# A change to a kernel

A Trainium2 kernel in raw Bass. Each change is traced through the code before it is run; then its result is given, and at the end why.

## The inputs

From the reference program:

~~~python
kernel_name = 'mk_recurrent_d1_jaxref_r2_1e5ea2'
~~~

The reference program's inputs, by name, type and shape:

~~~text
L0_attn_x: float32 [16, 1024, 512]
L0_attn_W_el: float32 [512, 24]
L0_attn_b_el: float32 [24]
L0_attn_W_le: float32 [24, 512]
L0_attn_b_le: float32 [512]
L0_ffn_router_w: float32 [8, 512]
L0_ffn_expert_weights: float32 [8, 512, 512]
~~~

## The kernel

This version passes the check below. Parts that the changes do not touch are left out, as marked.

~~~python
import math
from contextlib import ExitStack
import numpy as np
import concourse.bass as bass
from concourse import mybir
F32 = mybir.dt.float32
F16 = mybir.dt.float16
I32 = mybir.dt.int32
BF16 = mybir.dt.bfloat16
ALU = mybir.AluOpType
ACT = mybir.ActivationFunctionType
AXX = mybir.AxisListType.X
RMAX = bass.bass_isa.ReduceOp.max
P = 128
HALVES = 2
GOLAY_N, GOLAY_R = 24, 12
XS = 1024.0
CS = 16384.0
WS = 16384.0
EPS = 1e-5
INFO_W = 64
GT = 4
U = 4
BLOCKS = (2, 4, 8, 16, 32)
def fourier_constants(E):
    H = E // 2
    n = np.arange(H)
# ... lines 28 to 37 left out
    C = E // P
# ... lines 39 to 45 left out
def pair_path(NE):
    path = []
    for head in (0, *range(NE - 1, 1, -1)):
        path += [(head, b) for b in range(1, NE if head == 0 else head)]
    return path
def routing_constants(NE, cap, TB):
# ... lines 52 to 58 left out
    carry = np.tile(np.arange(TB) > 0, len(path))
# ... lines 60 to 64 left out
def build(nc, x_in, W_el, b_el, W_le, b_le, router_w, experts, consts, out):
    B, S, E = x_in.shape
    NE = experts.shape[0]
    N = B * S
    T = N // P
    C = E // P
    H = E // 2
    CH = H // P
    Q = H // 2
    TB = U * GT
    R = T // TB
    assert R == NE and Q == P
    NL = NE + GOLAY_N
    LH = 2
    NQ = NE * (NE - 1) // 2
    PATH = pair_path(NE)
    EXPERT_ORDER = (*range(1, NE), 0)
    DIFF_AT = (6, 1, 3, 4, 5, 0, 2, 7)
    LOW_AT = {1: 4, 2: 5, 3: 6, 9: 7}
    FIRST_TOKEN = (R - 1) * P * TB - 1
    NX = NQ
    NT = NX + T
    assert NX % U == 0 and T % U == 0 and T == P
    XR = NX // U
    MR = NT // U
    TROWS = NQ * T + 2 * P
    FILLS = 3
# ... lines 92 to 94 left out
    info_dram = nc.dram_tensor("token_info", (N, INFO_W), F32, kind="Internal").ap()
    info_tiles = info_dram.rearrange("(i k p q) w -> p i k (q w)", p=P, k=U, q=GT)
    pair_tokens = nc.dram_tensor("pair_tokens", (TROWS, P), I32, kind="Internal").ap()
    pair_slots = pair_tokens.rearrange("r (c o) -> (r c) o", o=1)
    extra_dram = nc.dram_tensor("extra_sums", (NX, P, E), F32, kind="Internal").ap()
    ctx = ExitStack()
    with ctx:
        def sb(name, shape, dt=F32):
            return ctx.enter_context(nc.sbuf_tensor(name, shape, dt))
        def sem(name):
            return ctx.enter_context(nc.semaphore(name))
# ... lines 106 to 110 left out
        CW = NE + 4 * NQ + NQ * TB + P + 2 + NQ + P
# ... lines 112 to 121 left out
        avg = sb("avg", [P, P])
        norm2 = sb("norm2", [P, NE])
        norm_all = sb("norm_all", [P, NE])
        wscale = sb("wscale", [P, NE, 2])
        unscale = sb("unscale", [P, NE])
        bel = sb("bel", [P, GOLAY_N])
        info = sb("info", [P, TB, INFO_W])
        lat = sb("lat", [P, NL, TB])
        latT = sb("latT", [P, 2, GT * P])
        st6 = sb("st6", [P, TB, 6])
        dev = sb("dev", [P, 4, TB])
        mean2 = sb("mean2", [P, 2, TB])
        rt1 = sb("rt1", [P, 4, TB])
        minus2r = sb("minus2r", [P, TB])
        rsc = sb("rsc", [P, 5, NE, TB])
        rsm = sb("rsm", [P, 15, TB])
        bits = sb("bits", [P, GOLAY_N, TB], F16)
# ... lines 139 to 171 left out
        inf2 = sb("inf2", [P, U, INFO_W])
        psum = ctx.enter_context(nc.psum_tensor("banks", [P, 8, 512], F32))
# ... lines 174 to 213 left out
        (m1, m2, _, _, zs, d2, e2, p1, p2, den, w1, w2, nlow, nhigh, slotf) = (rsm[:, i] for i in range(15))
        oh12, ux12 = marks[:, 2:4], rsc[:, 3:5]
        p12, w12 = (rsm[:, i:i + 2] for i in (7, 10))
        tokTl = latT[:, 0, 2 * P:3 * P]
        tokTf = latT[:, 0, 0:2 * P].rearrange("p (h t) -> p h t", h=2)
        to_tile = latT[:, 1, 0:2 * NT].rearrange("p (h t) -> p h t", h=2)
        onehot = xT4[:, :, :, :].rearrange("p b c n -> p (b c n)")[:, 0:T * 2 * NE].rearrange(
            "p (t s e) -> p t s e", s=2, e=NE)
        info_bits = info[:, :, 16:64].bitcast(BF16).rearrange("p t (g c) -> p t g c", g=3)
        def two(t, i):
            return t[:, i:i + 2 * E].rearrange("p (s e) -> p s e", s=2)
        def two16(t, i):
            return t[:, i:i + E].bitcast(F16).rearrange("p (s e) -> p s e", s=2)
        x2 = xb[:, 0:U * E].rearrange("p (s e) -> p s e", s=U)
        raw2, uv2, o2, ysb2, s2, sg2 = (two(xb, U * E + 2 * E * i) for i in range(6))
        yp2 = raw2[:, :, H:E]
        z2, t2, g2 = (two(arena, 2 * E * i) for i in range(3))
        NB = 2 * C + 1
        HB = NB * P // 2
# ... lines 233 to 237 left out
        bits2 = [t[:, 2 * E:2 * E + 96].bitcast(BF16) for t in parts[0:2]]
# ... lines 239 to 250 left out
        v["mv"] = v["mv"].rearrange("p (r k) -> p r k", r=2)
        def sems(names):
            return [sem(x) for x in names.split()]
        ld_x01, ld_cst, ld_small, ld_router = sems("ld_x01 ld_cst ld_small ld_router")
# ... lines 255 to 262 left out
        norm_ready, norm_red, norm_root, wsc_ready, wpm_ready, whi_ready, wsum_ready, wlo_ready = sems(
            "norm_ready norm_red norm_root wsc_ready wpm_ready whi_ready wsum_ready wlo_ready")
        sort_init, iota_ready = sems("sort_init iota_ready")
        t1_done, t1_copied, mm1_done, latT_copied, back_done, lat_copied = sems(
            "t1_done t1_copied mm1_done latT_copied back_done lat_copied")
        stats_ready, aggr_ready, var_ready, sd_ready, newton, rstd_ready = sems(
            "stats_ready aggr_ready var_ready sd_ready newton rstd_ready")
        route_a, route_c, route_d, dx_ready, exp_ready, corr_ready, bits_copied = sems(
            "route_a route_c route_d dx_ready exp_ready corr_ready bits_copied")
        pairs_ready, rank_mm, slot_ready, info_ready, info_stored = sems(
            "pairs_ready rank_mm slot_ready info_ready info_stored")
        scattered = [sem(f"scattered{b}") for b in range(2)]
        o_seen = sem("o_seen")
        last_marks, last_mm = sems("last_marks last_mm")
        wdiff_ready, wadd_ready = sems("wdiff_ready wadd_ready")
        rows_ready, rows_loaded, rows_float, exps_mm, toks_mm, diag_ready, spread_mm, tiles_ready = sems(
            "rows_ready rows_loaded rows_float exps_mm toks_mm diag_ready spread_mm tiles_ready")
        ld_x2 = [sem(f"ld_x2_{i}") for i in range(U)]
        ld_e = [sem(f"ld_e{i}") for i in range(U)]
        stored = [sem(f"stored{i}") for i in range(2)]
# ... lines 283 to 289 left out
        bits_in, pad_ready, e_done, t_ready, z_ready, g_ready, y_done, y_copied, s_ready, sg_ready, o_ready = sems(
            "bits_in pad_ready e_done t_ready z_ready g_ready y_done y_copied s_ready sg_ready o_ready")
        yp_ready = sem("yp_ready")
        TURN = (0, 1, 3, 5)
        NORM_ROOT_AT = (R - 2, U - 1)
        block = ctx.enter_context(nc.Block())
        def after(eng, s, v):
            if isinstance(v, int) and v <= 0:
                return
            eng.wait_ge(s, v)
        def rounds(step):
            for i in range(R):
                for k in range(U):
                    step(i, k, last=(i == R - 1))
        def turned_early(i, k):
            return i == 0 and k == 0
        def main_rounds(eng, step):
            for k in range(U):
                step(XR, k)
            with eng.Fori(XR + 1, MR - 1) as i:
                for k in range(U):
                    step(i, k)
            for k in range(U):
                step(MR - 1, k, last=True)
        def first_main(i):
            return isinstance(i, int) and i == XR
        def extra(i):
            return isinstance(i, int) and i < XR
        def ring(i, k):
            return (i * U + k) % 4 if extra(i) else k % 2
        def turns_before(i, k):
            return 16 * ((i - XR) * (U // 2) + k // 2)
        def parts_free(eng, i, k):
            if extra(i) or (first_main(i) and k < 2):
                after(eng, uvT_done, i * U + k - 3)
            else:
                eng.wait_ge(turned[k % 2], turns_before(i, k))
        def at(i, k, ahead):
            return i + (k + ahead) // U, (k + ahead) % U
        @block.sync
        def _(sp):
            def load(i, k):
                after(sp, t1_done, GT * ((i - 1) * U + k + 1))
                after(sp, stats_ready, (i - 1) * U + k + 1)
                sp.dma_start(xbuf[:, k], x_tiles[:, i, k]).then_inc(ld_x[k], 16)
            def load_expert(e):
                if e == LH:
                    sp.wait_ge(pool_halves, 1)
                after(sp, wpm_ready, e - LH)
                after(sp, norm_ready, e - LH + 1)
                sp.dma_start(raw[:, e % LH], experts[e].rearrange("(c p) o -> p c o", p=P)).then_inc(ld_w[e % LH], 16)
# ... lines 341 to 348 left out
            for g in range(3):
                sp.dma_start(wle[32 * g:32 * g + GOLAY_N, :], W_le).then_inc(ld_small, 16)
                sp.dma_start(wle[32 * g + GOLAY_N:32 * g + GOLAY_N + 1, :], b_le.rearrange("(a e) -> a e", a=1)).then_inc(ld_small, 16)
            load_expert(0)
            load_expert(1)
# ... lines 354 to 370 left out
            def turn_main(i, k):
                m, b = (i - XR) * U + k, k % 2
                sp.wait_ge(split_ready, i * U + k + 1)
                sp.sem_inc(split_seen, 1)
                sp.wait_ge(bits_in, m + 1)
                sp.sem_inc(bits_seen, 1)
                if first_main(i) and k < 2:
                    sp.wait_ge(x_done, NX - 4 + k + 1)
                else:
                    sp.wait_ge(y_done, m - 1)
                sp.sem_inc(y_seen, 1)
                sp.dma_start_transpose(facing[b], parts[b]).then_inc(turned[b], 16)
            def extra_sum(i, k):
                m = (i - XR) * U + k
                if not first_main(i):
                    sp.wait_ge(t_ready, m - U + 1)
                    sp.sem_inc(sum_seen, 1)
                which = sp.value_load(tile_exp[0:1, 2, bass.ds(m, 1)], min_val=0, max_val=NX - 1)
                sp.dma_start(ebuf[:, k], extra_dram[bass.ds(which, 1)].rearrange("o p e -> p (o e)")).then_inc(ld_e[k], 16)
            def step(i, k, last=False):
                if not (last and k + 2 >= U):
                    turn_main(*at(i, k, 2))
                    extra_sum(*at(i, k, 2))
# ... lines 394 to 405 left out
        def _(pool):
            G = nc.gpsimd
            n = [0]
            def link(ins):
                n[0] += 1
                ins.then_inc(pch, 1)
                pool.wait_ge(pch, n[0])
# ... lines 413 to 420 left out
            G.tensor_copy(ident_b[:, :], ident[:, :])
            G.tensor_copy(ident_h[:, :], ident[:, :]).then_inc(ident_ready, 1)
            def token_ids(i, buf):
                G.iota(tok[:, buf, :], pattern=[[P * GT, U], [1, GT]], base=i * P * TB - FIRST_TOKEN,
                       channel_multiplier=GT).then_inc(iota_ready, 1)
            token_ids(R - 1, 1)
            link(G.memset(info[:, :, :], 0.0))
            G.memset(info_bits[:, :, :, GOLAY_N:GOLAY_N + 1], 1.0).then_inc(info_init, 1)
            def halves(e):
                w = raw[:, e % LH]
                pool.wait_ge(ld_w[e % LH], 16 * (e // LH + 1))
                G.tensor_tensor(diff[:, DIFF_AT[e]], w[:, 0:CH], w[:, CH:C], ALU.subtract).then_inc(wdiff_ready, 1)
                pool.wait_ge(wdiff_ready, 1)
                pool.wait_ge(norm_ready, e + 1)
                G.tensor_tensor(w[:, 0:CH], w[:, 0:CH], w[:, CH:C], ALU.add).then_inc(wadd_ready, 1)
                pool.wait_ge(wadd_ready, 1)
                G.tensor_tensor(quart[:, e, 0], w[:, 0], w[:, 1], ALU.add)
                G.tensor_tensor(quart[:, e, 1], w[:, 0], w[:, 1], ALU.subtract).then_inc(pool_halves, 1)
            def scatter(i, buf):
                after(pool, scattered[buf], 16 * TB * (i // 2))
                token_ids(i, buf)
                pool.wait_ge(iota_ready, i + 2)
                pool.wait_ge(slot_ready, i + 1)
                for t in range(TB):
                    pool.indirect_dma_start(
                        out=pair_slots, out_offset=bass.IndirectOffsetOnAxis(ap=slot[:, buf, t:t + 1], axis=0),
                        in_=tok[:, buf, t:t + 1], in_offset=None).then_inc(scattered[buf], 16)
# ... lines 448 to 452 left out
            for b in range(2):
                pool.wait_ge(scattered[b], 16 * TB * (R // 2 - b))
            pool.wait_ge(rows_ready, 1)
            for h in range(2):
                pool.indirect_dma_start(out=tokT[:, h], out_offset=None, in_=pair_tokens,
                                        in_offset=bass.IndirectOffsetOnAxis(ap=trow[:, h:h + 1], axis=1)).then_inc(rows_loaded, 16)
            pool.wait_ge(info_stored, 16 * R)
            def gather(k):
                tokens = bass.IndirectOffsetOnAxis(ap=gidx[:, k:k + 1], axis=0)
                pool.indirect_dma_start(out=x2[:, k], out_offset=None, in_=x_rows, in_offset=tokens,
                                        bounds_check=N - 1, oob_is_err=False).then_inc(ld_x2[k], 16)
                pool.indirect_dma_start(out=inf2[:, k], out_offset=None, in_=info_dram, in_offset=tokens,
                                        bounds_check=N - 1, oob_is_err=False).then_inc(ld_x2[k], 16)
            def scatter_out(k):
                pool.indirect_dma_start(out=out_rows, out_offset=bass.IndirectOffsetOnAxis(ap=sidx[:, k:k + 1], axis=0),
                                        in_=o2[:, k % 2], in_offset=None,
                                        bounds_check=N - 1, oob_is_err=False).then_inc(stored[k % 2], 16)
            def extra_coef(n):
                k = n % U
                pool.wait_ge(ld_x2[k], 32 * (n // U + 1))
                after(pool, x_scaled, n - U + 1)
                c = 8 + PATH[n][1]
                G.tensor_tensor(cab[:, k, 0:1], inf2[:, k, c:c + 1], tq[:, 7, n:n + 1], ALU.mult).then_inc(coef_ready, 1)
            def main_coef(i, k):
                m = (i - XR) * U + k
                pool.wait_ge(ld_x2[k], 32 * (i + 1))
                if not (first_main(i) and k < 2):
                    pool.wait_ge(coef_sum, m - 1)
                G.tensor_tensor(ctmp[:, k % 2], onehot[:, bass.ds(m, 1)].rearrange("p o s e -> p (o s) e"),
                                inf2[:, k, 8:8 + NE].unsqueeze(1).broadcast_to([P, 2, NE]), ALU.mult).then_inc(coef_mul, 1)
            def extra_prepare(n):
                if n + 1 < NX:
                    extra_coef(n + 1)
                pool.wait_ge(gidx_ready, n + U + 1)
                pool.wait_ge(split_ready, n + 1)
                pool.wait_ge(coef_ready, n + 1)
                gather(n % U)
            def step(i, k, last=False):
                m, j, b = (i - XR) * U + k, i * U + k, k % 2
                pool.wait_ge(sg_ready, m + 1)
                if not (first_main(i) and k < 2):
                    pool.wait_ge(stored[b], 16 * ((i - XR) * (U // 2) + k // 2))
                G.tensor_tensor(o2[:, b], sg2[:, b], x2[:, k], ALU.add).then_inc(o_ready, 1)
                if not (last and k + 2 >= U):
                    main_coef(*at(i, k, 2))
                pool.wait_ge(sidx_ready, m + 1)
                if not last:
                    pool.wait_ge(gidx_ready, j + U + 1)
                pool.wait_ge(o_ready, m + 1)
                pool.sem_inc(o_seen, 1)
                if not last:
                    gather(k)
                scatter_out(k)
# ... lines 506 to 519 left out
        def _(act):
            def turn_copy(i, k, q):
                t = (i * U + k) * GT + q
                act.wait_ge(t1_done, t + 1)
                if q == 0:
                    after(act, mm1_done, i * U + k - 1)
                nc.scalar.activation(xT4[:, k % 2, :, q * P:(q + 1) * P], psum[:, TURN[q]].rearrange("p (c n) -> p c n", c=C),
                                     ACT.Copy).then_inc(t1_copied, 1)
            def norm(e):
                act.wait_ge(ld_w[e % LH], 16 * (e // LH + 1))
                nc.scalar.activation(w_lo[:, e].bitcast(BF16), raw[:, e % LH], ACT.Square,
                                     accum_out=norm2[:, e:e + 1]).then_inc(norm_ready, 1)
# ... lines 532 to 555 left out
            nc.scalar.activation(wcat[:, :, 0:NE], psum[:, 4, H:H + C * NE].rearrange("p (c n) -> p c n", c=C),
                                 ACT.Copy, scale=-0.5).then_inc(m_copied, 1)
            norm(1)
            def high(e):
                nc.scalar.activation(w_hi[:, e, 0:CH], quart[:, e], ACT.Copy, scale=wscale[:, e, 1:2])
                nc.scalar.activation(w_hi[:, e, CH:C], diff[:, DIFF_AT[e]], ACT.Copy, scale=wscale[:, e, 0:1]).then_inc(whi_ready, 1)
            def latT_copy(i, k):
                g = i * U + k
                act.wait_ge(mm1_done, g + 1)
                after(act, back_done, g - 1)
                nc.scalar.activation(latT[:, k % 2], psum[:, 2], ACT.Copy).then_inc(latT_copied, 1)
            def exps(n):
                act.wait_ge(dx_ready, n + 1)
                nc.scalar.activation(ex, dl, ACT.Exp)
                nc.scalar.activation(e2, d2, ACT.Exp).then_inc(exp_ready, 1)
            def bits_copy(n):
                act.wait_ge(corr_ready, n + 1)
                after(act, info_stored, 16 * n)
                for c in range(3):
                    last = nc.scalar.activation(info_bits[:, :, c, 0:GOLAY_N], bits.rearrange("p n t -> p t n"), ACT.Copy)
                last.then_inc(bits_copied, 1)
            def info_store(n):
                act.wait_ge(info_ready, n + 1)
                act.wait_ge(bits_copied, n + 1)
                act.dma_start(info_tiles[:, n], info[:, :, :].rearrange("p (k q) w -> p k (q w)", k=U)).then_inc(info_stored, 16)
            NORM_AT = {(0, 2): 2, (1, 0): 3, (2, 0): 4, (3, 0): 5, (4, 0): 6, (5, 0): 7}
            def step1(i, k, last):
                ahead = not (last and k + 1 >= U)
                if ahead and not turned_early(i, k):
                    turn_copy(*at(i, k, 1), 0)
                    turn_copy(*at(i, k, 1), 1)
                latT_copy(i, k)
                if ahead and not turned_early(i, k):
                    turn_copy(*at(i, k, 1), 2)
                    turn_copy(*at(i, k, 1), 3)
                if i >= 2 and k == 0:
                    info_store(i - 2)
                if (i, k) in NORM_AT:
                    norm(NORM_AT[i, k])
                if i >= 1 and k == 1:
                    exps(i - 1)
                if k == 2:
                    act.wait_ge(var_ready, i + 1)
                    nc.scalar.activation(rt1[:, 1], rt1[:, 0], ACT.Sqrt).then_inc(sd_ready, 1)
                    if i >= 1:
                        bits_copy(i - 1)
                if (i, k) == NORM_ROOT_AT:
                    act.wait_ge(norm_red, 1)
                    nc.scalar.activation(norm_all[:, :], psum[:, 2, 0:NE], ACT.Sqrt, scale=float(E)).then_inc(norm_root, 1)
            act.wait_ge(info_init, 1)
            rounds(step1)
            info_store(R - 2)
# ... lines 608 to 613 left out
            for e in EXPERT_ORDER:
                high(e)
            def bits_part(i, k):
                b = k % 2
                act.wait_ge(ld_x2[k], 32 * (i + 1))
                parts_free(act, i, k)
                nc.scalar.activation(bits2[b], inf2[:, k, 16:64].bitcast(BF16), ACT.Copy).then_inc(bits_in, 1)
            def gather_index(i, k):
                nc.scalar.activation(gidx[:, k:k + 1], tile_tok[:, bass.ds(i * U + k, 1)], ACT.Copy).then_inc(gidx_ready, 1)
            def high_part(i, k):
                n, b = i * U + k, k % 2
                act.wait_ge(uv_ready, n + 1)
                parts_free(act, i, k)
                nc.scalar.activation(hi4[ring(i, k)], uv2[:, b], ACT.Copy, scale=inf2[:, k, 1:2]).then_inc(hi_ready, 1)
            def turned_copy(n):
                act.wait_ge(uvT_done, n + 1)
                after(act, x_done, n - 3)
                nc.scalar.activation(hl4[n % 4], psum[:, n % 2].bitcast(F16).rearrange("p (v c n) -> p v c n", v=2, c=C),
                                     ACT.Copy).then_inc(hl_ready, 1)
            def extra_step(n):
                k, b = n % U, n % 2
# ... lines 635 to 644 left out
                after(act, acc_ready, n - 1)
                nc.scalar.activation(t2[:, b], psum[:, 4 + k], ACT.Copy, scale=cab[:, k, 0:1]).then_inc(x_scaled, 1)
            def step(i, k, last=False):
                m, b = (i - XR) * U + k, k % 2
                if not (last and k + 2 >= U):
                    high_part(*at(i, k, 2))
                act.wait_ge(y_done, m + 1)
                if not (first_main(i) and k < 2):
                    act.wait_ge(s_ready, m - 1)
                nc.scalar.activation(ysb2[:, b, Q:E], psum[:, 2 + b, Q:E], ACT.Copy, scale=1.0 / (XS * CS)).then_inc(y_copied, 1)
                act.wait_ge(z_ready, m + 1)
                if not (first_main(i) and k < 2):
                    act.wait_ge(sg_ready, m - 1)
                nc.scalar.activation(g2[:, b], z2[:, b], ACT.Silu, bias=inf2[:, k, 2:3]).then_inc(g_ready, 1)
                if not (last and k + 2 >= U):
                    bits_part(*at(i, k, 2))
                if not first_main(i):
                    act.wait_ge(stored[b], 16 * ((i - XR - 1) * (U // 2) + k // 2 + 1))
                nc.scalar.activation(sidx[:, k:k + 1], tile_tok[:, bass.ds(i * U + k, 1)], ACT.Copy).then_inc(sidx_ready, 1)
                if not last:
                    gather_index(i + 1, k)
# ... lines 666 to 679 left out
        def _(dve):
            n = [0]
            def link(ins):
                n[0] += 1
                ins.then_inc(dch, 1)
                dve.wait_ge(dch, n[0])
            def chain(s, base):
                c = [0]
                def link_in(ins, beside=None):
                    c[0] += 1
                    ins.then_inc(s, 1)
                    if beside:
                        beside()
                    dve.wait_ge(s, base + c[0])
                return link_in
            V = nc.vector
# ... lines 696 to 785 left out
            def scales():
                dve.wait_ge(norm_root, 1)
                link(V.tensor_scalar(norm_all[:, :], norm_all[:, :], 1e-18, None, ALU.max))
                link(V.reciprocal(wscale[:, :, 0], norm_all[:, :]))
                V.tensor_scalar(unscale[:, :], norm_all[:, :], 0.5 / (XS * WS), None, ALU.mult)
                V.tensor_scalar(wscale[:, :, 1], wscale[:, :, 0], WS / 2, None, ALU.mult)
                link(V.tensor_scalar(wscale[:, :, 0], wscale[:, :, 0], WS, None, ALU.mult))
                dve.sem_inc(wsc_ready, 1)
            def low_sums(n):
                e = EXPERT_ORDER[n]
                dve.wait_ge(whi_ready, n + 1)
                V.scalar_tensor_tensor(w_lo[:, e, 0:CH], quart[:, e], wscale[:, e, 1:2], w_hi[:, e, 0:CH], ALU.mult,
                                       ALU.subtract).then_inc(wsum_ready, 1)
            def low_differences(n):
                e = EXPERT_ORDER[n]
                dve.wait_ge(wsum_ready, n + 1)
                V.scalar_tensor_tensor(w_lo[:, e, CH:C], diff[:, DIFF_AT[e]], wscale[:, e, 0:1], w_hi[:, e, CH:C], ALU.mult,
                                       ALU.subtract).then_inc(wlo_ready, 1)
            def low_parts(n):
                if n + 1 < NE:
                    low_sums(n + 1)
                low_differences(n)
            def stat(i, k, q):
                if q == 0:
                    dve.wait_ge(ld_x[k], 16 * (i + 1))
                ins = V.bn_stats(st6[:, k * GT + q], xbuf[:, k, q])
                if q == GT - 1:
                    ins.then_inc(stats_ready, 1)
            def deviations(i):
                dve.wait_ge(stats_ready, U * (i + 1))
                mean_e, sq_e, mean_o, sq_o = (st6[:, :, c] for c in (1, 2, 4, 5))
                V.tensor_tensor(dev[:, 0], mean_e, mean_o, ALU.subtract)
                V.scalar_tensor_tensor(dev[:, 1], sq_e, E * EPS, sq_o, ALU.add, ALU.add)
                V.tensor_tensor(mean2[:, i % 2], mean_e, mean_o, ALU.add).then_inc(aggr_ready, 1)
                dve.wait_ge(aggr_ready, 2 * i + 1)
                V.scalar_tensor_tensor(dev[:, 3], dev[:, 0], 0.25, dev[:, 0], ALU.mult, ALU.mult).then_inc(aggr_ready, 1)
                dve.wait_ge(aggr_ready, 2 * i + 2)
                V.scalar_tensor_tensor(rt1[:, 0], dev[:, 1], 1.0 / E, dev[:, 3], ALU.mult, ALU.add).then_inc(var_ready, 1)
            NONE = [None] * (U - 1) * GT
            def newton_steps(i):
                ve, sd, r0, rt = (rt1[:, c] for c in range(4))
                def first():
                    dve.wait_ge(sd_ready, i + 1)
                    V.reciprocal(r0, sd).then_inc(newton, 1)
                def square():
                    dve.wait_ge(newton, 3 * i + 1)
                    V.tensor_tensor(rt, r0, r0, ALU.mult).then_inc(newton, 1)
                def product():
                    dve.wait_ge(newton, 3 * i + 2)
                    V.tensor_tensor(rt, rt, ve, ALU.mult).then_inc(newton, 1)
                def final():
                    dve.wait_ge(newton, 3 * i + 3)
                    V.scalar_tensor_tensor(minus2r[:, :], rt, 3.0, r0, ALU.subtract, ALU.mult).then_inc(rstd_ready, 1)
                return [first, square, product, final, None]
            def over(a):
                return a.rearrange("p n t -> p t n")
            def each(a, m):
                return a.unsqueeze(1).broadcast_to([P, m, TB])
            def along(a, m):
                return a.unsqueeze(2).broadcast_to([P, m, TB])
            def tiles_of(i, k):
                return [lambda q=q: stat(i, k, q) for q in range(GT)]
            def choose(n, beside=NONE):
                lk = chain(route_a, 11 * n)
                dve.wait_ge(rstd_ready, n + 1)
                dve.wait_ge(back_done, U * (n + 1))
                V.tensor_tensor(lat[:, :, :], psum[:, 4, 0:TB * NL].rearrange("p (t n) -> p n t", n=NL), each(minus2r[:, :], NL),
                                ALU.mult).then_inc(lat_copied, 1)
                dve.wait_ge(lat_copied, n + 1)
                after(dve, bits_copied, n)
                V.tensor_tensor(bits[:, :, :], lat[:, NE:NL], along(bel[:, :], GOLAY_N), ALU.is_gt)
                lk(V.tensor_reduce(m1, over(lg), AXX, ALU.max), beside[0])
                V.tensor_reduce(rsm[:, 12:14], bits.rearrange("p (h n) t -> p h t n", h=2), AXX, ALU.add)
                lk(V.tensor_tensor(dl, lg, each(m1, NE), ALU.subtract), beside[1])
                V.scalar_tensor_tensor(fix, nlow, 4.0, nhigh, ALU.mult, ALU.add)
                lk(V.scalar_tensor_tensor(sc, dl, 0.0, along(ramp_h[:, :], NE), ALU.is_equal, ALU.mult), beside[2])
                V.tensor_scalar(fix, fix, 3.0, None, ALU.is_le)
                lk(V.tensor_reduce(mx1, over(sc), AXX, ALU.max), beside[3])
                V.tensor_tensor(fixadd[:, :, :], bits[:, GOLAY_R:], each(fix, GOLAY_R), ALU.mult)
                lk(V.tensor_tensor(oh1, sc, each(mx1, NE), ALU.is_equal), beside[4])
                V.tensor_tensor(bits[:, 0:GOLAY_R], bits[:, 0:GOLAY_R], fixadd[:, :, :], ALU.add).then_inc(corr_ready, 1)
                lk(V.scalar_tensor_tensor(l2, oh1, -3e38, dl, ALU.mult, ALU.add), beside[5])
                V.tensor_reduce(d2, over(l2), AXX, ALU.max).then_inc(dx_ready, 1)
                if beside[6]:
                    beside[6]()
                dve.wait_ge(dx_ready, n + 1)
                lk(V.tensor_tensor(eq, l2, each(d2, NE), ALU.is_equal), beside[7])
                lk(V.tensor_tensor(sc, eq, along(ramp_h[:, :], NE), ALU.mult), beside[8])
                lk(V.tensor_reduce(mx2, over(sc), AXX, ALU.max), beside[9])
                V.tensor_tensor(oh2, sc, each(mx2, NE), ALU.is_equal)
                V.tensor_tensor(kmin, mx1, mx2, ALU.min)
                lk(V.tensor_tensor(kmax, mx1, mx2, ALU.max), beside[10])
                lk(V.scalar_tensor_tensor(kmax, kmax, float(NE), kmin, ALU.mult, ALU.add), beside[11])
                V.tensor_tensor(pairs[:, :, :], each(kmax, NQ), along(key_h[:, :], NQ), ALU.is_equal).then_inc(pairs_ready, 1)
            def weigh(n, beside=NONE):
                lk = chain(route_c, 7 * n)
                dve.wait_ge(exp_ready, n + 1)
                V.tensor_reduce(zs, over(ex), AXX, ALU.add)
                after(dve, info_stored, 16 * n)
                V.tensor_scalar(info[:, :, 0], mean2[:, n % 2], 2.0, None, ALU.mult)
                lk(V.tensor_scalar(info[:, :, 1], minus2r[:, :], -0.5 * XS, None, ALU.mult), beside[0])
                lk(V.reciprocal(p1, zs), beside[1])
                lk(V.tensor_tensor(p2, e2, p1, ALU.mult), beside[2])
                lk(V.scalar_tensor_tensor(den, p1, 1e-6, p2, ALU.add, ALU.add), beside[3])
                lk(V.reciprocal(den, den))
                lk(V.tensor_tensor(w12, p12, each(den, 2), ALU.mult))
                V.tensor_tensor(p12, p12, w12, ALU.mult)
                lk(V.tensor_tensor(ux12, oh12, w12.unsqueeze(2).broadcast_to([P, 2, NE, TB]), ALU.mult))
                V.tensor_tensor(info[:, :, 2], p1, p2, ALU.add)
                V.tensor_tensor(info[:, :, 8:8 + NE].rearrange("p t e -> p e t"), ux12[:, 0], ux12[:, 1],
                                ALU.add).then_inc(info_ready, 1)
            def place(n, buf, earlier, beside=NONE):
                lk = chain(route_d, 5 * n)
                totals = psum[:, 7, 0:NQ * TB].rearrange("p (q t) -> p q t", q=NQ)
                within = psum[:, 6, 0:NQ * TB].rearrange("p (q t) -> p q t", q=NQ)
                dve.wait_ge(rank_mm, n + 1)
                lk(V.tensor_tensor(totals[:, :, 0], totals[:, :, 0], used[:, :], ALU.add), beside[0])
                lk(V.tensor_tensor_scan(ranks.rearrange("p q t -> p (q t)"), carry_c, psum[:, 7, 0:NQ * TB], 0.0,
                                        ALU.mult, ALU.add), beside[1])
                V.tensor_copy(used[:, :], ranks[:, :, TB - 1])
                lk(V.tensor_tensor(slots[:, :, :], within, ranks[:, :, :], ALU.add), beside[2])
                lk(V.tensor_tensor(slots[:, :, :], slots[:, :, :], pairs[:, :, :], ALU.mult), beside[3])
                lk(V.tensor_reduce(slotf, over(slots), AXX, ALU.add))
                after(dve, scattered[buf], 16 * TB * earlier)
                V.tensor_copy(slot[:, buf, :], slotf).then_inc(slot_ready, 1)
            def halves(e):
                w = raw[:, e % LH]
                dve.wait_ge(ld_w[e % LH], 16 * (e // LH + 1))
                link(V.tensor_tensor(diff[:, DIFF_AT[e]], w[:, 0:CH], w[:, CH:C], ALU.subtract))
                dve.wait_ge(norm_ready, e + 1)
                link(V.tensor_tensor(w[:, 0:CH], w[:, 0:CH], w[:, CH:C], ALU.add))
                V.tensor_tensor(quart[:, e, 0], w[:, 0], w[:, 1], ALU.add)
                V.tensor_tensor(quart[:, e, 1], w[:, 0], w[:, 1], ALU.subtract).then_inc(wpm_ready, 1)
            def step1(i, k, last):
                following = NONE if last else tiles_of(i + 1, 0)
                if i >= 1 and k == 0:
                    choose(i - 1, beside=tiles_of(i, 1) + tiles_of(i, 2) + tiles_of(i, 3))
                if (i, k) == (R - 1, 1):
                    scales()
                if k == 1:
                    if i == 0:
                        for tile in tiles_of(i, 1) + tiles_of(i, 2) + tiles_of(i, 3):
                            tile()
                    deviations(i)
                    if i + 2 < NE:
                        halves(i + 2 if i else 1)
                if i >= 1 and k == 2:
                    place(i - 1, (i - 1) % 2, (i - 1) // 2, beside=following)
                if k == 3:
                    if i >= 1:
                        weigh(i - 1, beside=newton_steps(i))
                    else:
                        for step in following:
                            step()
                        halves(2)
                        for step in newton_steps(i)[0:4]:
                            step()
            dve.wait_ge(sort_init, 1)
            dve.wait_ge(info_init, 1)
            for tile in tiles_of(0, 0):
                tile()
            rounds(step1)
            choose(R - 1)
            weigh(R - 1)
            count, end, start, tile_of, base, within, before, live, again, seen, newest, settled = (tq[:, c] for c in range(12))
# ... lines 951 to 955 left out
            V.tensor_tensor(seen, used[:, :], region_c, ALU.subtract)
            dve.wait_ge(rank_mm, R)
            link(V.tensor_reduce(newest, totals, AXX, ALU.add))
            link(V.tensor_tensor(count, seen, newest, ALU.add))
# ... lines 960 to 1036 left out
            def marks_alike():
                dve.wait_ge(exps_mm, 1)
                V.tensor_copy(tile_exp[:, :, :], psum[0:1, 2, 0:3 * P].rearrange("o (v t) -> o v t", v=3)).then_inc(tiles_ready, 1)
                dve.wait_ge(spread_mm, 1)
                V.tensor_tensor(onehot, psum[:, 3, 0:2 * P].rearrange("p (s t) -> p t s", s=2).unsqueeze(3).broadcast_to([P, T, 2, NE]),
                                iota_c[:, 0:NE].unsqueeze(1).unsqueeze(1).broadcast_to([P, T, 2, NE]),
                                ALU.is_equal).then_inc(marks_ready, 1)
            def marks_scaled():
                dve.wait_ge(marks_ready, 1)
                V.tensor_tensor(onehot, onehot, unscale[:, :].unsqueeze(1).unsqueeze(1).broadcast_to([P, T, 2, NE]),
                                ALU.mult).then_inc(marks_ready, 1)
# ... lines 1048 to 1058 left out
            def low_part(i, k):
                n, b = i * U + k, k % 2
                dve.wait_ge(hi_ready, n + 1)
                parts_free(dve, i, k)
                V.scalar_tensor_tensor(lo4[ring(i, k)], uv2[:, b], inf2[:, k, 1:2], hi4[ring(i, k)], ALU.mult,
                                       ALU.subtract).then_inc(split_ready, 1)
            def main_coef(i, k):
                m = (i - XR) * U + k
                dve.wait_ge(coef_mul, m + 1)
                if first_main(i):
                    dve.wait_ge(x_scaled, NX - U + k + 1)
                V.tensor_reduce(cab[:, k], ctmp[:, k % 2], AXX, ALU.add).then_inc(coef_sum, 1)
            def extra_step(n):
# ... lines 1072 to 1082 left out
                if n + 1 >= NX:
                    main_coef(*at(n // U, n % U, 1))
            def step(i, k, last=False):
                m, b = (i - XR) * U + k, k % 2
                early = first_main(i) and k < 2
                if early:
                    halves_of(*at(i, k, 2))
                    low_part(*at(i, k, 2))
                dve.wait_ge(ld_e[k], 16 * (i - XR + 1))
                dve.wait_ge(coef_sum, m + 1)
                dve.wait_ge(e_done, 2 * m + 1)
                V.scalar_tensor_tensor(t2[:, b], psum[:, 4 + b], cab[:, k, 0:1], ebuf[:, k], ALU.mult,
                                       ALU.add).then_inc(t_ready, 1)
                ahead = not (last and k + 2 >= U) and not early
                if ahead:
                    halves_of(*at(i, k, 2))
                dve.wait_ge(e_done, 2 * m + 2)
                if not (first_main(i) and k < 2):
                    dve.wait_ge(g_ready, m - 1)
                dve.wait_ge(t_ready, m + 1)
                V.scalar_tensor_tensor(z2[:, b], psum[:, 6 + b], cab[:, k, 1:2], t2[:, b], ALU.mult,
                                       ALU.add).then_inc(z_ready, 1)
                if ahead:
                    low_part(*at(i, k, 2))
                if not (last and k + 1 >= U):
                    main_coef(*at(i, k, 1))
                dve.wait_ge(y_copied, m + 1)
                for part, sign in enumerate((ALU.add, ALU.subtract)):
                    ins = V.scalar_tensor_tensor(yp2[:, b, part * Q:(part + 1) * Q], psum[:, 2 + b, 0:Q], 1.0 / (XS * CS),
                                                 ysb2[:, b, Q:H], ALU.mult, sign)
                ins.then_inc(yp_ready, 1)
                dve.wait_ge(yp_ready, m + 1)
                for part, sign in enumerate((ALU.add, ALU.subtract)):
                    ins = V.tensor_tensor(s2[:, b, part * H:(part + 1) * H], yp2[:, b, 0:H], ysb2[:, b, H:E], sign)
                ins.then_inc(s_ready, 1)
                if not (first_main(i) and k < 2):
                    dve.wait_ge(o_ready, m - 1)
                dve.wait_ge(g_ready, m + 1)
                dve.wait_ge(s_ready, m + 1)
                V.tensor_tensor(sg2[:, b], s2[:, b], g2[:, b], ALU.mult).then_inc(sg_ready, 1)
# ... lines 1123 to 1140 left out
        def _(pe):
# ... lines 1142 to 1147 left out
            def turn(i, k, q):
                t = (i * U + k) * GT + q
                if q == 0:
                    pe.wait_ge(ld_x[k], 16 * (i + 1))
                after(pe, t1_copied, t - GT + 1)
                for c in range(C):
                    last = nc.tensor.transpose(psum[:, TURN[q], c * P:(c + 1) * P], xbuf[:, k, q, c * P:(c + 1) * P], ident[:, :])
                last.then_inc(t1_done, 1)
# ... lines 1156 to 1181 left out
            def logits(i, k):
                g = i * U + k
                pe.wait_ge(t1_copied, GT * (g + 1))
                after(pe, latT_copied, g)
                for c in range(C):
                    last = mm(psum[:, 2], wcat[:, c], xT4[:, k % 2, c], start=(c == 0), stop=(c == C - 1))
                last.then_inc(mm1_done, 1)
            def turn_back(i, k):
                pe.wait_ge(latT_copied, i * U + k + 1)
                after(pe, lat_copied, i)
                for q in range(GT):
                    t = k * GT + q
                    last = nc.tensor.transpose(psum[:, 4, t * NL:(t + 1) * NL], latT[0:NL, k % 2, q * P:(q + 1) * P],
                                               ident[0:NL, 0:NL])
                last.then_inc(back_done, 1)
            def rank(n):
                pe.wait_ge(pairs_ready, n + 1)
                onehot = pairs.rearrange("p q t -> p (q t)")
                mm(psum[:, 6, 0:NQ * TB], nbefore[:, :], onehot, start=True, stop=True)
                mm(psum[:, 7, 0:NQ * TB], ones[:, :], onehot, start=True, stop=True).then_inc(rank_mm, 1)
            def step1(i, k, last):
                ahead = not (last and k + 1 >= U)
                nxt = at(i, k, 1)
                if ahead and not turned_early(i, k):
                    turn(*nxt, 0)
                    turn(*nxt, 1)
                logits(i, k)
                if i >= 1 and k == 2:
                    rank(i - 1)
                if ahead and not turned_early(i, k):
                    turn(*nxt, 2)
                    turn(*nxt, 3)
                turn_back(i, k)
                if (i, k) == NORM_ROOT_AT:
                    pe.wait_ge(norm_ready, NE)
                    mm(psum[:, 2, 0:NE], avg[:, :], norm2[:, :], start=True, stop=True).then_inc(norm_red, 1)
                    pe.wait_ge(norm_root, 1)
# ... lines 1219 to 1245 left out
            def turn_extra(n):
                pe.wait_ge(split_ready, n + 1)
                after(pe, hl_ready, n - 1)
                facing_bank = psum[:, n % 2].bitcast(F16).rearrange("p (v c n) -> p v c n", v=2, c=C)
                for v_, part in enumerate((hi4[n % 4], lo4[n % 4])):
                    for c in range(C):
                        last = nc.tensor.transpose(facing_bank[:, v_, c], part[:, c * P:(c + 1) * P], ident_h[:, :])
                last.then_inc(uvT_done, 1)
            def extra_step(n):
                k = n % U
                if n + 1 < NX:
                    turn_extra(n + 1)
                after(pe, x_scaled, n - U + 1)
                pe.wait_ge(hl_ready, n + 1)
                pe.wait_ge(wlo_ready, min(n + 1, NE - 1))
                expert(psum[:, 4 + k], k, PATH[n][1]).then_inc(x_done, 1)
            def step(i, k, last=False):
                m, b = (i - XR) * U + k, k % 2
                which = [pe.value_load(tile_exp[0:1, c, bass.ds(m, 1)], min_val=0, max_val=NE - 1) for c in range(2)]
                hi, lo = hl4[b][:, 0], hl4[b][:, 1]
                if first_main(i) and k < 2:
                    pe.wait_ge(x_scaled, NX - U + k + 1)
                else:
                    pe.wait_ge(t_ready, m - 1)
                pe.wait_ge(turned[b], turns_before(i, k) + 16)
                expert(psum[:, 4 + b], b, which[0]).then_inc(e_done, 1)
                if first_main(i) and k < 2:
                    pe.wait_ge(x_scaled, NX - U + k + 3)
                else:
                    pe.wait_ge(z_ready, m - 1)
                expert(psum[:, 6 + b], b, which[1]).then_inc(e_done, 1)
                if not (first_main(i) and k < 2):
                    pe.wait_ge(s_ready, m - 1)
                yb = psum[:, 2 + b]
                mm(yb, bT2[b], wle3[:, :], start=True, stop=False)
                for c in range(C):
                    if c < 2:
                        ys, fh, fl = yb[:, c * Q:(c + 1) * Q], cq_hi[:, c], cq_lo[:, c]
                    else:
                        ys, fh, fl = yb[:, H:E], c_hi[:, c - 2], c_lo[:, c - 2]
                    mm(ys, hi[:, c], fh, start=False, stop=False)
                    mm(ys, hi[:, c], fl, start=False, stop=False)
                    end = mm(ys, lo[:, c], fh, start=False, stop=(c == C - 1))
                end.then_inc(y_done, 1)
# ... lines 1290 to 1296 left out
_INS = ["L0_attn_x", "L0_attn_W_el", "L0_attn_b_el", "L0_attn_W_le", "L0_attn_b_le", "L0_ffn_router_w",
        "L0_ffn_expert_weights"]
def kernel(**inputs):
# ... lines 1300 to 1303 left out
    for name in _INS:
        a = np.ascontiguousarray(inputs[name])
        arrays[f"in_{name}"] = a
        args.append(nc.dram_tensor(f"in_{name}", a.shape, mybir.dt.from_np(a.dtype), kind="ExternalInput").ap())
# ... lines 1308 to 1312 left out
    args.append(nc.dram_tensor("in_consts", table.shape, F32, kind="ExternalInput").ap())
    args.append(nc.dram_tensor("out_0", shape, F32, kind="ExternalOutput").ap())
# ... lines 1315 to 1318 left out
~~~

## The check

Each version is built for the chip and then run in the instruction-level simulator with its race detector on. The run must end, and the outputs must be finite and agree with the reference within bounds. A version can fail by a data race, a semaphore race, a deadlock, NaN or inf, wrong values, a read of memory that it has not written, or a refusal by the build. The simulator fills memory that was never written with NaN and refuses most reads of bytes that still belong to an earlier tile. The race detector takes semaphore waits and drains, with what follows from them, as order. Queue order serves between TensorE's matmuls and transposes, except in the row-tile case below; on another engine it does not order a compute instruction's write after an earlier compute instruction's read, whatever the distance. It also counts as data races, when nothing orders them, two engines on one PSUM bank and 32-partition quadrant, reads included; two matmuls from different row tiles of one tiling mode into one bank and quadrant; and two Pool instructions in which different Q7 cores both read or both write the same 16 partitions, the cores being counted from each operand's start partition. A wait on an engine's compute instruction covers its earlier compute instructions. Most reads of SBUF or PSUM bytes last written under another tensor's name are refused, padding included.

## Change 1, to the kernel above

~~~diff
--- before.py
+++ after.py
@@ -18,7 +18,7 @@
 CS = 16384.0
 WS = 16384.0
 EPS = 1e-5
-INFO_W = 64
+INFO_W = 32
 GT = 4
 U = 4
 BLOCKS = (2, 4, 8, 16, 32)
@@ -125,7 +125,7 @@
         wscale = sb("wscale", [P, NE, 2])
         unscale = sb("unscale", [P, NE])
         bel = sb("bel", [P, GOLAY_N])
-        info = sb("info", [P, TB, INFO_W])
+        info = sb("info", [P, 2, TB, INFO_W])
         lat = sb("lat", [P, NL, TB])
         latT = sb("latT", [P, 2, GT * P])
         st6 = sb("st6", [P, TB, 6])
@@ -219,7 +219,7 @@
         to_tile = latT[:, 1, 0:2 * NT].rearrange("p (h t) -> p h t", h=2)
         onehot = xT4[:, :, :, :].rearrange("p b c n -> p (b c n)")[:, 0:T * 2 * NE].rearrange(
             "p (t s e) -> p t s e", s=2, e=NE)
-        info_bits = info[:, :, 16:64].bitcast(BF16).rearrange("p t (g c) -> p t g c", g=3)
+        info_bits = info[:, :, :, 16:INFO_W].bitcast(BF16)
         def two(t, i):
             return t[:, i:i + 2 * E].rearrange("p (s e) -> p s e", s=2)
         def two16(t, i):
@@ -269,8 +269,8 @@
             "stats_ready aggr_ready var_ready sd_ready newton rstd_ready")
         route_a, route_c, route_d, dx_ready, exp_ready, corr_ready, bits_copied = sems(
             "route_a route_c route_d dx_ready exp_ready corr_ready bits_copied")
-        pairs_ready, rank_mm, slot_ready, info_ready, info_stored = sems(
-            "pairs_ready rank_mm slot_ready info_ready info_stored")
+        pairs_ready, rank_mm, slot_ready, info_ready = sems("pairs_ready rank_mm slot_ready info_ready")
+        info_stored = [sem(f"info_stored{b}") for b in range(2)]
         scattered = [sem(f"scattered{b}") for b in range(2)]
         o_seen = sem("o_seen")
         last_marks, last_mm = sems("last_marks last_mm")
@@ -424,7 +424,7 @@
                 G.iota(tok[:, buf, :], pattern=[[P * GT, U], [1, GT]], base=i * P * TB - FIRST_TOKEN,
                        channel_multiplier=GT).then_inc(iota_ready, 1)
             token_ids(R - 1, 1)
-            link(G.memset(info[:, :, :], 0.0))
+            link(G.memset(info[:, :, :, :], 0.0))
             G.memset(info_bits[:, :, :, GOLAY_N:GOLAY_N + 1], 1.0).then_inc(info_init, 1)
             def halves(e):
                 w = raw[:, e % LH]
@@ -456,7 +456,8 @@
             for h in range(2):
                 pool.indirect_dma_start(out=tokT[:, h], out_offset=None, in_=pair_tokens,
                                         in_offset=bass.IndirectOffsetOnAxis(ap=trow[:, h:h + 1], axis=1)).then_inc(rows_loaded, 16)
-            pool.wait_ge(info_stored, 16 * R)
+            for b in range(2):
+                pool.wait_ge(info_stored[b], 16 * (R // 2))
             def gather(k):
                 tokens = bass.IndirectOffsetOnAxis(ap=gidx[:, k:k + 1], axis=0)
                 pool.indirect_dma_start(out=x2[:, k], out_offset=None, in_=x_rows, in_offset=tokens,
@@ -570,14 +571,13 @@
                 nc.scalar.activation(e2, d2, ACT.Exp).then_inc(exp_ready, 1)
             def bits_copy(n):
                 act.wait_ge(corr_ready, n + 1)
-                after(act, info_stored, 16 * n)
-                for c in range(3):
-                    last = nc.scalar.activation(info_bits[:, :, c, 0:GOLAY_N], bits.rearrange("p n t -> p t n"), ACT.Copy)
-                last.then_inc(bits_copied, 1)
+                after(act, info_stored[n % 2], 16 * (n // 2))
+                nc.scalar.activation(info_bits[:, n % 2, :, 0:GOLAY_N], bits.rearrange("p n t -> p t n"),
+                                     ACT.Copy).then_inc(bits_copied, 1)
             def info_store(n):
                 act.wait_ge(info_ready, n + 1)
                 act.wait_ge(bits_copied, n + 1)
-                act.dma_start(info_tiles[:, n], info[:, :, :].rearrange("p (k q) w -> p k (q w)", k=U)).then_inc(info_stored, 16)
+                act.dma_start(info_tiles[:, n], info[:, n % 2].rearrange("p (k q) w -> p k (q w)", k=U)).then_inc(info_stored[n % 2], 16)
             NORM_AT = {(0, 2): 2, (1, 0): 3, (2, 0): 4, (3, 0): 5, (4, 0): 6, (5, 0): 7}
             def step1(i, k, last):
                 ahead = not (last and k + 1 >= U)
@@ -594,11 +594,11 @@
                     norm(NORM_AT[i, k])
                 if i >= 1 and k == 1:
                     exps(i - 1)
-                if k == 2:
+                if i >= 1 and k == 2:
+                    bits_copy(i - 1)
+                if k == 3:
                     act.wait_ge(var_ready, i + 1)
                     nc.scalar.activation(rt1[:, 1], rt1[:, 0], ACT.Sqrt).then_inc(sd_ready, 1)
-                    if i >= 1:
-                        bits_copy(i - 1)
                 if (i, k) == NORM_ROOT_AT:
                     act.wait_ge(norm_red, 1)
                     nc.scalar.activation(norm_all[:, :], psum[:, 2, 0:NE], ACT.Sqrt, scale=float(E)).then_inc(norm_root, 1)
@@ -617,7 +617,8 @@
                 b = k % 2
                 act.wait_ge(ld_x2[k], 32 * (i + 1))
                 parts_free(act, i, k)
-                nc.scalar.activation(bits2[b], inf2[:, k, 16:64].bitcast(BF16), ACT.Copy).then_inc(bits_in, 1)
+                nc.scalar.activation(bits2[b].rearrange("p (g c) -> p g c", g=3),
+                                     inf2[:, k, 16:INFO_W].bitcast(BF16).unsqueeze(1).broadcast_to([P, 3, 32]), ACT.Copy).then_inc(bits_in, 1)
             def gather_index(i, k):
                 nc.scalar.activation(gidx[:, k:k + 1], tile_tok[:, bass.ds(i * U + k, 1)], ACT.Copy).then_inc(gidx_ready, 1)
             def high_part(i, k):
@@ -836,7 +837,7 @@
                 def final():
                     dve.wait_ge(newton, 3 * i + 3)
                     V.scalar_tensor_tensor(minus2r[:, :], rt, 3.0, r0, ALU.subtract, ALU.mult).then_inc(rstd_ready, 1)
-                return [first, square, product, final, None]
+                return [first, square, product, final]
             def over(a):
                 return a.rearrange("p n t -> p t n")
             def each(a, m):
@@ -881,18 +882,18 @@
                 lk = chain(route_c, 7 * n)
                 dve.wait_ge(exp_ready, n + 1)
                 V.tensor_reduce(zs, over(ex), AXX, ALU.add)
-                after(dve, info_stored, 16 * n)
-                V.tensor_scalar(info[:, :, 0], mean2[:, n % 2], 2.0, None, ALU.mult)
-                lk(V.tensor_scalar(info[:, :, 1], minus2r[:, :], -0.5 * XS, None, ALU.mult), beside[0])
+                after(dve, info_stored[n % 2], 16 * (n // 2))
+                V.tensor_scalar(info[:, n % 2, :, 0], mean2[:, n % 2], 2.0, None, ALU.mult)
+                lk(V.tensor_scalar(info[:, n % 2, :, 1], minus2r[:, :], -0.5 * XS, None, ALU.mult), beside[0])
                 lk(V.reciprocal(p1, zs), beside[1])
                 lk(V.tensor_tensor(p2, e2, p1, ALU.mult), beside[2])
                 lk(V.scalar_tensor_tensor(den, p1, 1e-6, p2, ALU.add, ALU.add), beside[3])
-                lk(V.reciprocal(den, den))
-                lk(V.tensor_tensor(w12, p12, each(den, 2), ALU.mult))
+                lk(V.reciprocal(den, den), beside[4])
+                lk(V.tensor_tensor(w12, p12, each(den, 2), ALU.mult), beside[5])
                 V.tensor_tensor(p12, p12, w12, ALU.mult)
-                lk(V.tensor_tensor(ux12, oh12, w12.unsqueeze(2).broadcast_to([P, 2, NE, TB]), ALU.mult))
-                V.tensor_tensor(info[:, :, 2], p1, p2, ALU.add)
-                V.tensor_tensor(info[:, :, 8:8 + NE].rearrange("p t e -> p e t"), ux12[:, 0], ux12[:, 1],
+                lk(V.tensor_tensor(ux12, oh12, w12.unsqueeze(2).broadcast_to([P, 2, NE, TB]), ALU.mult), beside[6])
+                V.tensor_tensor(info[:, n % 2, :, 2], p1, p2, ALU.add)
+                V.tensor_tensor(info[:, n % 2, :, 8:8 + NE].rearrange("p t e -> p e t"), ux12[:, 0], ux12[:, 1],
                                 ALU.add).then_inc(info_ready, 1)
             def place(n, buf, earlier, beside=NONE):
                 lk = chain(route_d, 5 * n)
@@ -918,28 +919,29 @@
                 V.tensor_tensor(quart[:, e, 1], w[:, 0], w[:, 1], ALU.subtract).then_inc(wpm_ready, 1)
             def step1(i, k, last):
                 following = NONE if last else tiles_of(i + 1, 0)
-                if i >= 1 and k == 0:
-                    choose(i - 1, beside=tiles_of(i, 1) + tiles_of(i, 2) + tiles_of(i, 3))
+                if i == 0:
+                    if k in (1, 2):
+                        for tile in tiles_of(i, k) + (tiles_of(i, 3) if k == 2 else []):
+                            tile()
+                        halves(k)
+                    if k == 3:
+                        deviations(i)
+                        for step in following + newton_steps(i):
+                            step()
+                    return
+                if k == 0:
+                    choose(i - 1, beside=tiles_of(i, 1) + tiles_of(i, 2) + NONE)
                 if (i, k) == (R - 1, 1):
                     scales()
-                if k == 1:
-                    if i == 0:
-                        for tile in tiles_of(i, 1) + tiles_of(i, 2) + tiles_of(i, 3):
-                            tile()
+                if k == 1 and i + 2 < NE:
+                    halves(i + 2)
+                if k == 2:
+                    place(i - 1, (i - 1) % 2, (i - 1) // 2, beside=tiles_of(i, 3))
                     deviations(i)
-                    if i + 2 < NE:
-                        halves(i + 2 if i else 1)
-                if i >= 1 and k == 2:
-                    place(i - 1, (i - 1) % 2, (i - 1) // 2, beside=following)
                 if k == 3:
-                    if i >= 1:
-                        weigh(i - 1, beside=newton_steps(i))
-                    else:
-                        for step in following:
-                            step()
-                        halves(2)
-                        for step in newton_steps(i)[0:4]:
-                            step()
+                    steps = newton_steps(i)
+                    weigh(i - 1, beside=following[0:4] + steps[0:3])
+                    steps[3]()
             dve.wait_ge(sort_init, 1)
             dve.wait_ge(info_init, 1)
             for tile in tiles_of(0, 0):
~~~

### Trace

**1. The hunks in order.**
- `INFO_W` goes from 64 to 32. This sets the row width of `info_dram`, `info` and `inf2`.
- `info` becomes `[P, 2, TB, INFO_W]`, two halves chosen by `n % 2`.
- `info_bits` becomes `[P, 2, TB, 32]` in BF16, with one copy of the bits instead of three.
- `info_stored` becomes two semaphores.
- Pool: the memset covers both halves, and the final wait is per semaphore.
- ACT: `bits_copy` and `info_store` address a half; Sqrt moves from k==2 to k==3; `bits_part` broadcasts 32 columns three times.
- DVE: `newton_steps` loses its trailing None; `weigh` takes seven beside steps and addresses a half; `step1` moves stats, `deviations`, `halves` and newton steps.

**2. Shapes and space.** U=4, GT=4, TB=16, R=8, NE=8. `info` was 16·64·4 = 4096 B per partition and is now 2·16·32·4 = 4096 B. `inf2` shrinks from 1024 B to 512 B. Columns 16:32 hold 16 fp32, which is 32 BF16: bits in 0..23, the one in 24, zeros in 25..31. Columns 0, 1, 2 and 8..15 stay clear of them. `info_tiles[:, n]` is `[P, 4, 128]`, and `info[:, n % 2].rearrange("p (k q) w -> p k (q w)", k=U)` is also `[P, 4, 128]`. The shapes agree.

**3. First writers.** Are columns 3..7 and 25..31 of the second half written before the store reads them? `link(G.memset(info[:, :, :, :], 0.0))` covers both halves, and the link orders it before the memset of column 24. ACT and DVE both wait on `info_init` before their rounds. All bytes have a writer under the name `info`.

**4. The tripled bits.** `bits2[b]` is 96 BF16 and is viewed as `[P, 3, 32]`. The input `inf2[:, k, 16:INFO_W].bitcast(BF16).unsqueeze(1).broadcast_to([P, 3, 32])` has step 0 in a free dim and the same element count. Each group gets 24 bits, a one and seven zeros, matching the `wle` rows at 32·g. The operands are in SBUF on ScalarE, and an input may repeat. The values equal the former three copies.

**5. Reuse of the halves.** Can round n write a half that store n-2 still reads? `bits_copy(n)` waits `info_stored[n % 2]` for 16·(n//2): n=0 and 1 wait for nothing, n=2 for 16 (store 0), n=7 for 48 (stores 1, 3, 5). `weigh(n)` waits for the same values. Store n is issued only after `info_ready` n+1, which follows that wait, so two stores on one semaphore are never in flight together. This respects the Trainium skill's DMA page, which warns of mixed completions on a shared semaphore. Pool's final wait is 16·4 = 64 on each, and each semaphore receives four stores. ACT issues store n-2 in its step (n,0), ahead of `bits_copy(n)` in (n+1,2). No race and no unreachable value here.

**6. Stats order.** `stats_ready` has to count tiles in (i,k) order, since `load` relies on it. Round 0 gives (0,0), then (0,1) at k=1, (0,2) and (0,3) at k=2, and (1,0) at k=3. A middle round gives (i,1) and (i,2) inside `choose`, (i,3) inside `place`, (i+1,0) inside `weigh`. In round 7 `following` is NONE, and (7,3) is still in `place(6)`. The order holds.

**7. List lengths.** `choose` indexes beside 0..11 and receives 4+4+12 entries. `place` indexes 0..3 and receives four. `weigh` indexes 0..6 and receives `following[0:4] + steps[0:3]`, seven; NONE has twelve. The chain in `weigh` still has seven `lk` calls, matching `chain(route_c, 7 * n)`.

**8. `st6`, `mean2` and `rt1`.** Does stat (i+1,0) overwrite `st6` while `deviations(i)` reads it? All `st6` reads are at or before the `mean2` instruction, and `dve.wait_ge(aggr_ready, 2 * i + 1)` covers them. `mean2[:, i % 2]` was last read by `weigh(i-2)`, whose first `lk` wait covers the read. `rt1[:, 0]` is rewritten after `product(i-1)`, which `final` awaited. ACT's Sqrt rewrites `rt1[:, 1]` after `var_ready`, which follows the wait on the reciprocal that read it. `r0` was read by `final(i-1)`, and `choose(i-1)` waits `rstd_ready` i before `first(i)`. Each reuse is behind a wait.

**9. `minus2r`.** `final` now comes after `weigh(i-1)`, which reads the old value for column 1. That read carries the first `lk`, so it is complete. `choose(i)` waits `rstd_ready` i+1. Correct generation throughout.

**10. ACT against DVE.** At (i,3) Sqrt waits `var_ready` i+1, from `deviations(i)` at DVE k=2 (k=3 in round 0). That follows `place(i-1)`, which needs `rank(i-1)` from PE step (i,2), which needs `choose(i-1)`. None of them needs Sqrt(i). DVE's `first` in `weigh` waits `sd_ready` i+1; before Sqrt, ACT needs only copies whose PE sources depend on `lat_copied` i. `exps(i-1)` at (i,1) and `bits_copy(i-1)` at (i,2) need only `choose(i-1)` and, for `bits_copy`, the earlier store on the same half. At (6,3) the norm root follows Sqrt(6), then `scales` runs at (7,1). No cycle.

**11. `halves` earlier than stats.** `halves(1)` needs `norm(1)`, issued before the rounds. `halves(2)` now sits at (0,2), ahead of stat (1,0); it needs `norm(2)` at ACT (0,2), which no longer has a `var_ready` wait near it. `load_expert(2)` itself waits only on `pool_halves` and `norm_ready`. The interleaving of loads on SP is left out (354 to 370), so only a `load(2,0)` ahead of `load_expert(2)` would matter, and no printed line shows that.
For i≥1, stat (i,3) now follows `halves(i+2)`. Could `load(i+1,3)` stand ahead of `load_expert(i+2)`? It needs `t1_done` of turn (i,3), which needs `turn_copy(i,2)` after `norm(i+2)`, so the expert load must come first already. Loads (i+1,0..2) need stats that precede `halves(i+2)`.

**12. `bits` and the tail.** `choose(n)` still waits `bits_copied` n, one count per round. `choose(7)` waits 7, from `bits_copy(6)` at ACT (7,2). Uses of `inf2` in `extra_step` and `halves_of` are left out; the printed column reads fit 32.

**13. Weighing.** No fault was found in values, ordering or counts. The riskiest access is the write of an `info` half while earlier stores are in flight, closed by `after(dve, info_stored[n % 2], 16 * (n // 2))` and its ACT twin. The residual doubt is the unseen SP order. The forecast is that the version passes.

Verdict before the run: it passes the check (chance of passing: 88 in 100).

### Result

The version passed the check. It also gave the right result on a Trainium2 chip.

## Why change 1 passed

A near version failed with a semaphore race:

~~~text
SemaphoreRace: Activation (I-1857) waits for semaphore $167 info_stored >= 16, which can be met by Activation (I-1765) (incremented it to 16) and also by Activation (I-1825) (incremented it to 32): on hardware the wait may pass after either.
~~~

From that version to this one:

~~~diff
--- before.py
+++ after.py
@@ -270,6 +270,6 @@
         route_a, route_c, route_d, dx_ready, exp_ready, corr_ready, bits_copied = sems(
             "route_a route_c route_d dx_ready exp_ready corr_ready bits_copied")
-        pairs_ready, rank_mm, slot_ready, info_ready, info_stored = sems(
-            "pairs_ready rank_mm slot_ready info_ready info_stored")
+        pairs_ready, rank_mm, slot_ready, info_ready = sems("pairs_ready rank_mm slot_ready info_ready")
+        info_stored = [sem(f"info_stored{b}") for b in range(2)]
         scattered = [sem(f"scattered{b}") for b in range(2)]
         o_seen = sem("o_seen")
@@ -457,5 +457,6 @@
                 pool.indirect_dma_start(out=tokT[:, h], out_offset=None, in_=pair_tokens,
                                         in_offset=bass.IndirectOffsetOnAxis(ap=trow[:, h:h + 1], axis=1)).then_inc(rows_loaded, 16)
-            pool.wait_ge(info_stored, 16 * R)
+            for b in range(2):
+                pool.wait_ge(info_stored[b], 16 * (R // 2))
             def gather(k):
                 tokens = bass.IndirectOffsetOnAxis(ap=gidx[:, k:k + 1], axis=0)
@@ -571,5 +572,5 @@
             def bits_copy(n):
                 act.wait_ge(corr_ready, n + 1)
-                after(act, info_stored, 16 * (n - 1))
+                after(act, info_stored[n % 2], 16 * (n // 2))
                 nc.scalar.activation(info_bits[:, n % 2, :, 0:GOLAY_N], bits.rearrange("p n t -> p t n"),
                                      ACT.Copy).then_inc(bits_copied, 1)
@@ -577,5 +578,5 @@
                 act.wait_ge(info_ready, n + 1)
                 act.wait_ge(bits_copied, n + 1)
-                act.dma_start(info_tiles[:, n], info[:, n % 2].rearrange("p (k q) w -> p k (q w)", k=U)).then_inc(info_stored, 16)
+                act.dma_start(info_tiles[:, n], info[:, n % 2].rearrange("p (k q) w -> p k (q w)", k=U)).then_inc(info_stored[n % 2], 16)
             NORM_AT = {(0, 2): 2, (1, 0): 3, (2, 0): 4, (3, 0): 5, (4, 0): 6, (5, 0): 7}
             def step1(i, k, last):
@@ -882,5 +883,5 @@
                 dve.wait_ge(exp_ready, n + 1)
                 V.tensor_reduce(zs, over(ex), AXX, ALU.add)
-                after(dve, info_stored, 16 * (n - 1))
+                after(dve, info_stored[n % 2], 16 * (n // 2))
                 V.tensor_scalar(info[:, n % 2, :, 0], mean2[:, n % 2], 2.0, None, ALU.mult)
                 lk(V.tensor_scalar(info[:, n % 2, :, 1], minus2r[:, :], -0.5 * XS, None, ALU.mult), beside[0])
~~~

The riskiest place is reuse of an `info` half. `bits_copy(n)` and `weigh(n)` write half `n % 2`, which store n-2 may still be reading. The guard is `after(act, info_stored[n % 2], 16 * (n // 2))` and its DVE twin, with each store incrementing `info_stored[n % 2]`.

The near version kept one semaphore and waited for `16 * (n - 1)`. The message's wait for 16 on Activation fits `bits_copy(2)` (likely), in ACT step (3,2). By then ACT has issued store 0 at (2,0) and store 1 at (3,0). The message says two increments, to 16 and to 32, can meet that wait. The DMA page gives the rule behind it: a DMA's 16 is made up by engines that finish independently, so a later DMA's early increments can fill an earlier one's count. The wait could then pass while store 0 still reads half 0.

With two semaphores, store 1 counts on `info_stored[1]`. Only store 0 can bring `info_stored[0]` to 16, because store 2 needs `info_ready` 3. That count follows `weigh(2)`, which has itself waited for `info_stored[0]` at 16. No two stores are then in flight on one semaphore. This version passed the simulator and gave the right result on a chip; the near version on a chip is not run.

The trace in hindsight. The forecast was right, for the right cause. Step 5 decided it: its values (0 for n=0 and 1, 16 for n=2, 48 for n=7, final 64) recount correctly, and it names the shared-semaphore hazard that the near version met.

Step 10 is false in "before Sqrt, ACT needs only copies": even beside the `exps` and `bits_copy` it then names, ACT also passes `info_store(i - 2)`, which waits on `info_ready`, and `norm`, which waits on `ld_w`. `info_ready` i-1 comes from `weigh(i-2)` in the previous round, so that wait adds no cycle.

Step 11's SP order and step 5's fourth store on `info_stored[1]` (store 7) rested on left-out lines. The pass settles both doubts for this version.

To carry over. When a buffer fed to DMA stores is doubled so that two stores can be in flight, check that each half has its own semaphore and that each wait counts only that half's stores, unless every increment that a wait does not count is ordered after that wait or after the increments that it counts.
